# A change to a kernel

A Trainium2 kernel in Tile for eight cores. Each change is traced through the code before it is run; then its result is given, and at the end why.

## The inputs

From the reference program:

~~~python
kernel_name = 'mk_decoder_preln_d1_seqx_r4_526f86'
~~~

The reference program's inputs, by name, type and shape, before any split over the cores:

~~~text
x: bfloat16 [4, 512, 512]
ctx_2048: bfloat16 [4, 512, 512]
L0_attn_Wq: bfloat16 [512, 512]
L0_attn_Wk: bfloat16 [128, 512]
L0_attn_Wv: bfloat16 [128, 512]
L0_attn_Wo: bfloat16 [512, 512]
L0_ffn_w_gate: bfloat16 [2048, 512]
L0_ffn_w_up: bfloat16 [2048, 512]
L0_ffn_w_down: bfloat16 [512, 2048]
~~~

## The kernel

This version passes the check below. Lines that stand in the diff are not repeated here, as marked.

~~~python
import numpy as np
from concourse import bass, mybir
# ... lines 3 to 8 stand in the diff
GROUPS = [list(range(8))]
NEG = -1e30
MAGIC = 12582912.0
EPS = 1e-5
def input_shard_spec():
    c8 = ("core_a", "core_b", "hbm")
    return {
        "x": (("core_a", "core_b"), None, None),
        "ctx_2048": (("core_a", "core_b"), None, None),
        "L0_ffn_w_gate": (c8, None),
        "L0_ffn_w_up": (c8, None),
        "L0_ffn_w_down": (None, c8),
    }
def kernel(tc, ins, outs):
    nc = tc.nc
    out = outs[0]
    V, S, G, T_ = nc.vector, nc.scalar, nc.gpsimd, nc.tensor
    from contextlib import ExitStack
    with ExitStack() as es:
        cp = es.enter_context(tc.sbuf_pool(name="const", bufs=1))
# ... lines 29 to 37 stand in the diff
                out=xn[:, t], in_=ins["x"][0, t * 128:(t + 1) * 128, :])
        wnat = {}
        for n, q in (("L0_attn_Wq", nc.sync), ("L0_attn_Wk", nc.scalar), ("L0_attn_Wv", nc.scalar)):
            o = ins[n].shape[0]
            wnat[n] = cp.tile([128, o // 128, 512], BF, name=n)
            q.dma_start(out=wnat[n][:], in_=ins[n][:, :].rearrange("(t p) i -> p t i", p=128))
        fw = cp.tile([128, 3, 1024], BF, name="fw")
        nc.scalar.dma_start(out=fw[:, 0].rearrange("p (t i) -> p t i", t=2),
                            in_=ins["L0_ffn_w_gate"][:, :].rearrange("(t p) i -> p t i", p=128))
        nc.sync.dma_start(out=fw[:, 1].rearrange("p (t i) -> p t i", t=2),
                          in_=ins["L0_ffn_w_up"][:, :].rearrange("(t p) i -> p t i", p=128))
        nc.scalar.dma_start(out=fw[:, 2].rearrange("p (t i) -> p t i", t=4),
                            in_=ins["L0_ffn_w_down"][:, :].rearrange("(t p) i -> p t i", p=128))
        wo = cp.tile([128, 4, 512], BF, name="wo")
        nc.sync.dma_start(out=wo[:], in_=ins["L0_attn_Wo"][:, :].rearrange("(t p) i -> p t i", p=128))
        pid = nc.partition_id()
        par = pid % 2
        xo = cp.tile([128, 2, 512], BF, name="xo")
        co = cp.tile([128, 2, 512], BF, name="co")
        for dst, src in ((xo, ins["x"]), (co, ins["ctx_2048"])):
            v = src[0, :, :].rearrange("(t s w p) f -> s w p t f", t=2, s=2, w=2)
            for s in range(2):
                nc.sync.dma_start(out=dst[64 * s:64 * s + 64, :, :], in_=v[s, bass.ds(par, 1)])
        ident = cp.tile([128, 128], BF, name="ident")
        make_identity(nc, ident[:])
        ones = cp.tile([128, 128], F32, name="ones")
        G.memset(ones[:], 1.0)
        nhalf = cp.tile([128, 4], F32, name="nhalf")
# ... lines 66 to 92 stand in the diff
        V.memset(wqT[:], 0.0)
        wkT = cp.tile([128, 4, 8, 32], BF, name="wkT")
        V.memset(wkT[:], 0.0)
        vp = cp.tile([128, 4, 8, 17], BF, name="vp")
        G.memset(vp[:], 1.0)
        vT = cp.tile([128, 2, 4, 2, 65], BF, name="vT")
        G.memset(vT[:], 1.0)
        def layernorm_stats(src, n, tag):
            st = wk.tile([128, n, 6], F32, name="st" + tag)
            mv = wk.tile([128, n, 2], F32, name="mv" + tag)
            rs = wk.tile([128, n], F32, name="rs" + tag)
            for t in range(n):
                V.bn_stats(st[:, t], src(t))
                V.bn_aggr(mv[:, t], st[:, t])
            G.tensor_scalar(rs[:], mv[:, :, 1], EPS, None, ALU.add)
            G.tensor_tensor(rs[:], rs[:], nhalf[:, 0:n], ALU.pow)
            return mv, rs
        xl = cp.tile([128, 4, 512], BF, name="xl")
        xlT = cp.tile([128, 4, 512], BF, name="xlT")
# ... lines 112 to 137 stand in the diff
            pm = ps_m.tile([128, 512], F32, name="mm")
# ... lines 139 to 167 stand in the diff
        junk = w1.tile([128, 1024], BF, name="junk")
        for m in range(3):
            S.activation(junk[:], fw[:, m], ACT.Abs, accum_out=asum[:, m:m + 1])
        pm = ps_m.tile([128, 4], F32, name="mm")
        T_.matmul(pm[:], ones[:], asum[:], start=True, stop=True)
# ... lines 173 to 179 stand in the diff
        wsc = cp.tile([128, 4], F32, name="wsc")
        V.tensor_reduce(wsc[:], tot_all[:].rearrange("p r f -> p f r"), axis=AX.X, op=ALU.add)
        V.tensor_scalar(wsc[:], wsc[:], 1.0 / 1048576.0, EPS, ALU.mult, ALU.add)
        thr = cp.tile([128, 2, 4], F32, name="thr")
        V.tensor_scalar(thr[:, 0], wsc[:], 0.5, None, ALU.mult)
        V.tensor_scalar(thr[:, 1], wsc[:], -0.5, None, ALU.mult)
        wq_all = cp.tile([128, 3, 8, 1024], BF, name="wq_all")
        wq_mine = cp.tile([128, 3, 1024], BF, name="wq_mine")
        for m in range(3):
            if m < 2:
                pt = ps_m.tile([128, 4, 2, 128], BF, name="mm")
                for k in range(4):
                    for ob in range(2):
                        T_.transpose(pt[:, k, ob], fw[:, m, ob * 512 + k * 128:ob * 512 + (k + 1) * 128], ident[:])
            else:
                pt = ps_m.tile([128, 2, 4, 128], BF, name="mm")
# ... lines 196 to 327 stand in the diff
            V.tensor_scalar(xl3[:], x3[:, T], mv[:, 0, 0:1], rs[:, 0:1], ALU.subtract, ALU.mult)
            sc = wk.tile([128, 8], F32, name="sc")
# ... lines 330 to 384 stand in the diff
            ov = out[:, :, :].rearrange("b (t s w p) f -> t s p b w f", t=2, s=2, w=2)
            yv = ya[:].rearrange("p (b w) f -> p b w f", w=2)
            for s in range(2):
                for w in range(2):
                    (nc.sync if s == 0 else nc.scalar).dma_start(out=ov[T, s][:, :, w, :],
                                                                 in_=yv[64 * s:64 * s + 64, :, w, :])
~~~

## The check

Each version is built for the chip and then run in the instruction-level simulator with its race detector on. The run must end, and the outputs must be finite and agree with the reference within bounds. A version can fail by a data race, a semaphore race, a deadlock, NaN or inf, wrong values, a read of memory that it has not written, or a refusal by the build. The simulator fills memory that was never written with NaN and refuses most reads of bytes that still belong to an earlier tile. Tile gives a tile its slot at its first write; tiles of one tag take their slots in the order in which the code first writes them, while other ready work may be reordered; a deadlock over slots is found when the kernel is built.

## Change 1, to the kernel above

~~~diff
--- before.py
+++ after.py
@@ -3,6 +3,7 @@
 from concourse.masks import make_identity
 BF = mybir.dt.bfloat16
 F32 = mybir.dt.float32
+I8 = mybir.dt.int8
 ACT = mybir.ActivationFunctionType
 ALU = mybir.AluOpType
 AX = mybir.AxisListType
@@ -29,9 +30,10 @@
         wk = es.enter_context(tc.sbuf_pool(name="work", bufs=2))
         w1 = es.enter_context(tc.sbuf_pool(name="work1", bufs=1))
         pp = es.enter_context(tc.sbuf_pool(name="probs", bufs=3))
+        ps_x = es.enter_context(tc.psum_pool(name="ps_x", bufs=2))
         ps_s = es.enter_context(tc.psum_pool(name="ps_s", bufs=2))
         ps_o = es.enter_context(tc.psum_pool(name="ps_o", bufs=1))
-        ps_m = es.enter_context(tc.psum_pool(name="ps_m", bufs=2))
+        ps_m = es.enter_context(tc.psum_pool(name="ps_m", bufs=1))
         xn = cp.tile([128, 4, 512], BF, name="xn")
         for t in range(4):
             (nc.sync if t % 2 == 0 else nc.scalar).dma_start(
@@ -66,27 +68,25 @@
         G.memset(nhalf[:], -0.5)
         ones_b = cp.tile([128, 128], BF, name="ones_b")
         G.memset(ones_b[:], 1.0)
-        big = cp.tile([128, 320], BF, name="big")
+        sel = cp.tile([128, 2, 4, 64], BF, name="sel")
+        G.memset(sel[:], 0.0)
+        big = cp.tile([128, 2, 192], BF, name="big")
         G.memset(big[:], 0.0)
-        for t2 in range(2):
-            v = big[64 * t2:64 * t2 + 64, :]
-            G.affine_select(out=v, in_=v, compare_op=ALU.is_ge, fill=NEG, base=128 * t2 + 64,
-                            pattern=[[-1, 320]], channel_multiplier=1)
-        mk = cp.tile([128, 256], BF, name="mk")
-        G.tensor_copy(mk[:], big[:, bass.ds(64 - par * 64, 256)])
-        bigT = cp.tile([128, 128], BF, name="bigT")
-        G.memset(bigT[:], 0.0)
-        G.affine_select(out=bigT[:], in_=bigT[:], compare_op=ALU.is_ge, fill=NEG, base=0,
-                        pattern=[[1, 128]], channel_multiplier=-1)
-        mkT = cp.tile([128, 4, 64], BF, name="mkT")
-        for j in range(4):
-            G.tensor_copy(mkT[:, j], bigT[:, bass.ds(par * 64, 64)])
+        for i in range(4):
+            v = sel[32 * i:32 * i + 32]
+            G.affine_select(out=v, in_=v, compare_op=ALU.not_equal, fill=1.0, base=0,
+                            pattern=[[-32, 2], [0, 4], [1, 64]], channel_multiplier=-1)
+            v = big[32 * i:32 * i + 32]
+            G.affine_select(out=v, in_=v, compare_op=ALU.is_ge, fill=NEG, base=64,
+                            pattern=[[32, 2], [-1, 192]], channel_multiplier=1)
+        mk = cp.tile([128, 2, 128], BF, name="mk")
+        G.tensor_copy(mk[:], big[:, :, bass.ds(64 - par * 64, 128)])
         e16 = cp.tile([1, 4, 32], BF, name="e16")
         G.memset(e16[:], 0.0)
         G.memset(e16[:, :, 16:17], 1.0)
         onerow = cp.tile([1, 512], BF, name="onerow")
         G.memset(onerow[:], 1.0)
-        mxh = [cp.tile([128, 2, 4, 4, 32], BF, name="mxh%d" % T) for T in range(2)]
+        mxh = [cp.tile([128, 2, 2, 2, 4, 32], BF, name="mxh%d" % T) for T in range(2)]
         for T in range(2):
             G.memset(mxh[T][:], 0.0)
         wqT = cp.tile([128, 4, 4, 8, 32], BF, name="wqT")
@@ -112,26 +112,26 @@
         for t in range(4):
             mv, rs = layernorm_stats(lambda _: xn[:, t], 1, "a")
             V.tensor_scalar(xl[:, t], xn[:, t], mv[:, 0, 0:1], rs[:, 0:1], ALU.subtract, ALU.mult)
-            pt = ps_m.tile([128, 4, 128], BF, name="mm")
+            pt = ps_x.tile([128, 4, 128], BF, name="x")
             for k in range(4):
                 T_.transpose(pt[:, k], xl[:, t, k * 128:(k + 1) * 128], ident[:])
             V.tensor_copy(xlT[:, :, t * 128:(t + 1) * 128], pt[:])
         for k in range(4):
-            pt = ps_m.tile([128, 4, 128], BF, name="mm")
+            pt = ps_x.tile([128, 4, 128], BF, name="x")
             for ob in range(4):
                 T_.transpose(pt[:, ob], wnat["L0_attn_Wq"][:, ob, k * 128:(k + 1) * 128], ident[:])
-            V.tensor_copy(wqT[:, k, :, :, 0:16].rearrange("p j g d -> p g j d"),
+            S.copy(wqT[:, k, :, :, 0:16].rearrange("p j g d -> p g j d"),
                           pt[:].rearrange("p b (g j d) -> p (b g) j d", g=2, j=4))
-        pt = ps_m.tile([128, 4, 128], BF, name="mm")
+        pt = ps_x.tile([128, 4, 128], BF, name="x")
         for k in range(4):
             T_.transpose(pt[:, k], wnat["L0_attn_Wk"][:, 0, k * 128:(k + 1) * 128], ident[:])
-        V.tensor_copy(wkT[:, :, :, 0:16], pt[:].rearrange("p k (g d) -> p k g d", d=16))
+        S.copy(wkT[:, :, :, 0:16], pt[:].rearrange("p k (g d) -> p k g d", d=16))
         wvT = cp.tile([128, 4, 128], BF, name="wvT")
-        pt = ps_m.tile([128, 4, 128], BF, name="mm")
+        pt = ps_x.tile([128, 4, 128], BF, name="x")
         for k in range(4):
             T_.transpose(pt[:, k], wnat["L0_attn_Wv"][:, 0, k * 128:(k + 1) * 128], ident[:])
-        V.tensor_copy(wvT[:], pt[:])
-        qT = [cp.tile([128, 4, 256], BF, name="qT%d" % s) for s in range(2)]
+        S.copy(wvT[:], pt[:])
+        qT = [cp.tile([128, 4, 4, 64], BF, name="qT%d" % s) for s in range(2)]
         kT = [cp.tile([128, 512], BF, name="kT%d" % s) for s in range(2)]
         own = xlT[:].rearrange("p k (t w q) -> p k t w q", t=4, w=2)
         for s in range(2):
@@ -139,29 +139,157 @@
             for k in range(4):
                 T_.matmul(pm[:], wkT[:, k, 4 * s:4 * s + 4, :], xlT[:, k, :], start=(k == 0), stop=False)
             T_.matmul(pm[:], e16[:].rearrange("p c d -> p (c d)"), onerow[:], start=False, stop=True)
-            V.tensor_copy(kT[s][:], pm[:])
-            for j in range(4):
-                pm = ps_m.tile([128, 4, 64], F32, name="mm")
-                for k in range(4):
-                    T_.matmul(pm[:], wqT[:, k, j, 4 * s:4 * s + 4, :], own[:, k, :, bass.ds(par, 1), :],
-                              start=(k == 0), stop=(k == 3))
-                V.tensor_copy(qT[s][:, j, :], pm[:].rearrange("p t q -> p (t q)"))
+            S.copy(kT[s][:], pm[:])
+            for jp in range(2):
+                pm = ps_x.tile([128, 2, 4, 64], F32, name="x")
+                for jj in range(2):
+                    for k in range(4):
+                        T_.matmul(pm[:, jj], wqT[:, k, 2 * jp + jj, 4 * s:4 * s + 4, :], own[:, k, :, bass.ds(par, 1), :],
+                                  start=(k == 0), stop=(k == 3))
+                (V.tensor_copy if jp else S.copy)(qT[s][:, :, 2 * jp:2 * jp + 2, :].rearrange("p t j q -> p j t q"), pm[:])
         pm = ps_m.tile([128, 4, 128], F32, name="mm")
         for t in range(4):
             for k in range(4):
                 T_.matmul(pm[:, t], xlT[:, k, t * 128:(t + 1) * 128], wvT[:, k], start=(k == 0), stop=(k == 3))
-        V.tensor_copy(vp[:, :, :, 0:16], pm[:].rearrange("p t (g d) -> p t g d", d=16))
+        S.copy(vp[:, :, :, 0:16], pm[:].rearrange("p t (g d) -> p t g d", d=16))
         woT = cp.tile([128, 4, 512], BF, name="woT")
         for k in range(4):
-            pt = ps_m.tile([128, 4, 128], BF, name="mm")
+            pt = ps_x.tile([128, 4, 128], BF, name="x")
             for ob in range(4):
                 T_.transpose(pt[:, ob], wo[:, ob, k * 128:(k + 1) * 128], ident[:])
-            V.tensor_copy(woT[:, k].rearrange("p (b o) -> p b o", b=4), pt[:])
+            S.copy(woT[:, k].rearrange("p (b o) -> p b o", b=4), pt[:])
         for T in range(2):
-            pt = ps_m.tile([128, 4, 128], BF, name="mm")
+            pt = ps_x.tile([128, 4, 128], BF, name="x")
             for nb in range(4):
                 T_.transpose(pt[:, nb], co[:, T, nb * 128:(nb + 1) * 128], ident[:])
-            V.tensor_copy(vT[:, T, :, :, 0:64], pt[:].rearrange("p n (h c) -> p n h c", h=2))
+            S.copy(vT[:, T, :, :, 0:64], pt[:].rearrange("p n (h c) -> p n h c", h=2))
+        def max_pass(T, s):
+            for t2 in range(2):
+                t = 2 * T + t2
+                W = (t + 1) * 128
+                npk = 2 if t < 2 else 1
+                for jp0 in range(0, 2, npk):
+                    for c in range(4):
+                        r = slice(32 * c, 32 * c + 32)
+                        st = ps_x.tile([128, npk, W], F32, name="x")
+                        for i in range(npk):
+                            T_.matmul(st[:, i], qT[s][r, t, 2 * (jp0 + i):2 * (jp0 + i) + 2, :], kT[s][r, 0:W],
+                                      start=True, stop=False)
+                            for rb in range(2):
+                                T_.matmul(st[:, i, W - 128:W], sel[r, rb, 0:2, :], mk[r, rb, :],
+                                          start=False, stop=(rb == 1))
+                        V.tensor_reduce(mxh[T][:, s, t2, jp0:jp0 + npk, c, 16], st[:], axis=AX.X, op=ALU.max, negate=True)
+            q2 = wk.tile([128, 2, 4, 64], BF, name="q2_%d" % s)
+            pt = ps_m.tile([128, 4, 128], BF, name="mm")
+            for t2 in range(2):
+                for jp in range(2):
+                    T_.transpose(pt[:, t2 * 2 + jp], mxh[T][:, s, t2, jp].rearrange("p c d -> p (c d)"), ident[:])
+            V.tensor_tensor(q2[:].rearrange("p t j q -> p (t j q)"), pt[:].rearrange("p a b -> p (a b)"),
+                            qT[s][:, 2 * T:2 * T + 2].rearrange("p t j q -> p (t j q)"), ALU.add)
+            return q2
+        def exp_pass(T, s, q2, on):
+            ot = ps_o.tile([128, 4, 4, 17], F32, name="o")
+            first = True
+            for c in range(4):
+                g = 4 * s + c
+                r = slice(32 * c, 32 * c + 32)
+                prs = []
+                for k0 in range(0, 2 * T + 2, 2):
+                    st = ps_s.tile([128, 1024], F32, name="s")
+                    pr = pp.tile([128, 1024], BF, name="p")
+                    diag = k0 == 2 * T
+                    q = q2[r].rearrange("p t j q -> p j t q")
+                    T_.matmul(st[:, 0:512], kT[s][r, k0 * 128:(k0 + 1) * 128], q, start=True, stop=not diag)
+                    if diag:
+                        for rb in range(2):
+                            T_.matmul(st[:, 0:512].rearrange("p (j t q) -> p j t q", j=4, t=2)[:, :, 0, :],
+                                      mk[r, rb, :], sel[r, rb], start=False, stop=(rb == 1))
+                        T_.matmul(st[:, 512:768], kT[s][r, (k0 + 1) * 128:(k0 + 2) * 128], q2[r, 1], start=True, stop=False)
+                        for rb in range(2):
+                            T_.matmul(st[:, 512:768], mk[r, rb, :], sel[r, rb], start=False, stop=(rb == 1))
+                    else:
+                        T_.matmul(st[:, 512:1024], kT[s][r, (k0 + 1) * 128:(k0 + 2) * 128], q, start=True, stop=True)
+                    n = 768 if diag else 1024
+                    S.activation(pr[:, 0:n], st[:, 0:n], ACT.Exp, scale=0.25)
+                    prs.append(pr)
+                for j in range(4):
+                    for kt in range(2 * T + 1):
+                        p0 = (kt % 2) * 512 + j * 128
+                        T_.matmul(ot[:, c, j, :], prs[kt // 2][:, p0:p0 + 128], vp[:, kt, g, :],
+                                  start=first, stop=False, skip_group_check=True)
+                        first = False
+                for j in range(4):
+                    p0 = 512 + j * 64
+                    T_.matmul(ot[64:128, c, j, :], prs[-1][:, p0:p0 + 64], vp[:, 2 * T + 1, g, :],
+                              start=False, stop=True, skip_group_check=True)
+            ov = ot[:].rearrange("p c j d -> p (c j) d")
+            rr = wk.tile([128, 16], F32, name="rr")
+            V.reciprocal(rr[:], ov[:, :, 16])
+            V.tensor_tensor(on[:, s * 256:(s + 1) * 256].rearrange("p (a d) -> p a d", d=16), ov[:, :, 0:16],
+                            rr[:].unsqueeze(2).to_broadcast([128, 16, 16]), ALU.mult)
+        def attn_out(T, on):
+            pt = ps_m.tile([128, 4, 128], BF, name="mm")
+            for k in range(4):
+                T_.transpose(pt[:, k], on[:, k * 128:(k + 1) * 128], ident[:])
+            oT = wk.tile([128, 4, 128], BF, name="oT")
+            S.copy(oT[:], pt[:])
+            pm = ps_m.tile([128, 512], F32, name="mm")
+            for k in range(4):
+                T_.matmul(pm[:], oT[:, k], woT[:, k], start=(k == 0), stop=(k == 3))
+            x2 = wk.tile([128, 512], F32, name="x2")
+            V.tensor_tensor(x2[:], pm[:], xo[:, T], ALU.add)
+            mv, rs = layernorm_stats(lambda _: x2[:], 1, "b")
+            qx = wk.tile([128, 512], BF, name="qx")
+            V.tensor_scalar(qx[:], x2[:], mv[:, 0, 0:1], rs[:, 0:1], ALU.subtract, ALU.mult)
+            return x2, qx
+        x3 = cp.tile([128, 2, 512], F32, name="x3")
+        def xattn(T, x2, qx):
+            rn = wk.tile([128, 4, 2, 64], BF, name="rn")
+            dgs = []
+            for hh in range(2):
+                r = slice(64 * hh, 64 * hh + 64)
+                nm = wk.tile([128, 4], F32, name="nm")
+                dg = wk.tile([128, 4, 128], BF, name="dg")
+                for mb in range(4):
+                    st = ps_x.tile([128, 512], F32, name="x")
+                    T_.matmul(st[:], qx[r, mb * 128:(mb + 1) * 128], co[r, T, :], start=True, stop=True)
+                    V.tensor_reduce(nm[:, mb:mb + 1], st[:], axis=AX.X, op=ALU.max, negate=True)
+                    G.tensor_scalar(dg[:, mb], ident[:], nm[:, mb:mb + 1], None, ALU.mult)
+                dgs.append(dg)
+            for hh in range(2):
+                r = slice(64 * hh, 64 * hh + 64)
+                dg = dgs[hh]
+                prs = []
+                for half in range(2):
+                    st = ps_s.tile([128, 1024], F32, name="s")
+                    pr = pp.tile([128, 1024], BF, name="p")
+                    for n2 in range(2):
+                        nb = 2 * half + n2
+                        T_.matmul(st[:, n2 * 512:(n2 + 1) * 512], co[r, T, nb * 128:(nb + 1) * 128], qx[r, :],
+                                  start=True, stop=False)
+                    for n2 in range(2):
+                        T_.matmul(st[:, n2 * 512:(n2 + 1) * 512], ones_b[:], dg[:], start=False, stop=True)
+                    S.activation(pr[:], st[:], ACT.Exp, scale=0.125)
+                    prs.append(pr)
+                ot = ps_o.tile([128, 4, 65], F32, name="o")
+                for mb in range(4):
+                    for nb in range(4):
+                        p0 = (nb % 2) * 512 + mb * 128
+                        T_.matmul(ot[:, mb], prs[nb // 2][:, p0:p0 + 128], vT[:, T, nb, hh],
+                                  start=(nb == 0), stop=(nb == 3))
+                rx = wk.tile([128, 4], F32, name="rx")
+                V.reciprocal(rx[:], ot[:, :, 64])
+                V.tensor_tensor(rn[:, :, hh], ot[:, :, 0:64], rx[:].unsqueeze(2).to_broadcast([128, 4, 64]), ALU.mult)
+            pt = ps_m.tile([128, 4, 128], BF, name="mm")
+            for mb in range(4):
+                T_.transpose(pt[:, mb], rn[:, mb].rearrange("p h c -> p (h c)"), ident[:])
+            V.tensor_tensor(x3[:, T], x2[:], pt[:].rearrange("p a b -> p (a b)"), ALU.add)
+        on0 = wk.tile([128, 512], BF, name="on")
+        q2a = [max_pass(0, s) for s in range(2)]
+        for s in range(2):
+            exp_pass(0, s, q2a[s], on0)
+        x20, qx0 = attn_out(0, on0)
+        q2b0 = max_pass(1, 0)
         fwT = cp.tile([128, 3, 1024], BF, name="fwT")
         asum = cp.tile([128, 4], F32, name="asum")
         G.memset(asum[:], 0.0)
@@ -173,7 +301,7 @@
         tot = cp.tile([128, 4], F32, name="tot")
         V.tensor_copy(tot[:], pm[:])
         tot_all = cp.tile([128, 8, 4], F32, name="tot_all")
-        with tc.collective(replica_groups=GROUPS, shared_outs=[tot_all[:]], sems=1) as cc:
+        with tc.collective(replica_groups=GROUPS, shared_outs=[tot_all[:]], sems=1, stream="tot") as cc:
             (recv,) = cc.sems
             inc = cc.remote_dma_broadcast_einops(tot_all[:], tot[:], remote_sem=recv, repeat="R p f -> S p R f")
             cc.wait_inc(recv, inc, acquire=[tot_all[:]])
@@ -196,132 +324,23 @@
                 for ii in range(2):
                     for ob in range(4):
                         T_.transpose(pt[:, ii, ob], fw[:, m, ob * 256 + ii * 128:ob * 256 + (ii + 1) * 128], ident[:])
-            V.tensor_copy(fwT[:, m], pt[:].rearrange("p a b c -> p (a b c)"))
+            S.copy(fwT[:, m], pt[:].rearrange("p a b c -> p (a b c)"))
         for m in range(3):
             neg = w1.tile([128, 1024], BF, name="neg")
             V.tensor_scalar(neg[:], fwT[:, m], thr[:, 1, m:m + 1], None, ALU.is_lt)
             V.scalar_tensor_tensor(wq_mine[:, m], fwT[:, m], thr[:, 0, m:m + 1], neg[:], ALU.is_gt, ALU.subtract)
-            with tc.collective(replica_groups=GROUPS, shared_outs=[wq_all[:, m]], sems=1) as cc:
+            with tc.collective(replica_groups=GROUPS, shared_outs=[wq_all[:, m]], sems=1, stream="w%d" % m) as cc:
                 (recv,) = cc.sems
                 inc = cc.remote_dma_broadcast_einops(wq_all[:, m], wq_mine[:, m], remote_sem=recv,
                                                      repeat="R p f -> S p R f")
                 cc.wait_inc(recv, inc, acquire=[wq_all[:, m]])
-        x3 = cp.tile([128, 2, 512], F32, name="x3")
-        rr = cp.tile([128, 2, 2, 16], F32, name="rr")
-        rx = cp.tile([128, 2, 2, 4], F32, name="rx")
-        for T in range(2):
-            for g in range(8):
-                s, c = g // 4, g % 4
-                r0 = 32 * c
-                W = 256 * (T + 1)
-                nj = 4 // (T + 1)
-                for j0 in range(0, 4, nj):
-                    st = ps_s.tile([128, nj, W], F32, name="s")
-                    for j in range(nj):
-                        T_.matmul(st[:, j], qT[s][r0:r0 + 32, j0 + j, T * 128:(T + 1) * 128], kT[s][r0:r0 + 32, 0:W],
-                                  start=True, stop=False)
-                        T_.matmul(st[:, j, W - 256:W], ident[:], mk[:], start=False, stop=True)
-                    V.tensor_reduce(mxh[T][:, s, j0:j0 + nj, c, 16], st[:], axis=AX.X, op=ALU.max, negate=True)
-            q2 = [wk.tile([128, 4, 128], BF, name="q2_%d" % s) for s in range(2)]
-            for s in range(2):
-                pt = ps_m.tile([128, 4, 128], BF, name="mm")
-                for j in range(4):
-                    T_.transpose(pt[:, j], mxh[T][:, s, j].rearrange("p c d -> p (c d)"), ident[:])
-                V.tensor_tensor(q2[s][:], pt[:], qT[s][:, :, T * 128:(T + 1) * 128], ALU.add)
-            on = wk.tile([128, 512], BF, name="on")
-            for s in range(2):
-                ot = ps_o.tile([128, 4, 4, 17], F32, name="o")
-                for c in range(4):
-                    g = 4 * s + c
-                    r0 = 32 * c
-                    chunks = [[0, 1]] if T == 0 else [[0, 1], [2, 3]]
-                    prs = []
-                    for ch in chunks:
-                        st = ps_s.tile([128, 1024], F32, name="s")
-                        pr = pp.tile([128, 1024], BF, name="p")
-                        diag = ch[1] == 2 * T + 1
-                        for i, kt in enumerate(ch):
-                            q = q2[s][r0:r0 + 32]
-                            n = 512
-                            if kt == 2 * T + 1:
-                                q, n = q[:, :, 64:128], 256
-                            T_.matmul(st[:, i * 512:i * 512 + n], kT[s][r0:r0 + 32, kt * 128:(kt + 1) * 128], q,
-                                      start=True, stop=(kt < 2 * T))
-                            if kt == 2 * T:
-                                T_.matmul(st[:, i * 512:i * 512 + n].rearrange("p (j t q) -> p j t q", j=4, t=2)[:, :, 0, :],
-                                          ident[:], mkT[:], start=False, stop=True)
-                            elif kt == 2 * T + 1:
-                                T_.matmul(st[:, i * 512:i * 512 + n], ident[:], mkT[:], start=False, stop=True)
-                        n = 768 if diag else 1024
-                        S.activation(pr[:, 0:n], st[:, 0:n], ACT.Exp, scale=0.25)
-                        prs.append(pr)
-                    for j in range(4):
-                        for kt in range(2 * T + 2):
-                            pr = prs[kt // 2]
-                            if kt < 2 * T + 1:
-                                p0 = (kt % 2) * 512 + j * 128
-                                T_.matmul(ot[:, c, j, :], pr[:, p0:p0 + 128], vp[:, kt, g, :],
-                                          start=(kt == 0), stop=(kt == 2 * T))
-                            else:
-                                p0 = 512 + j * 64
-                                T_.matmul(ot[64:128, c, j, :], pr[:, p0:p0 + 64], vp[:, kt, g, :],
-                                          start=False, stop=True, skip_group_check=True)
-                ov = ot[:].rearrange("p c j d -> p (c j) d")
-                V.reciprocal(rr[:, T, s], ov[:, :, 16])
-                V.tensor_tensor(on[:, s * 256:(s + 1) * 256].rearrange("p (a d) -> p a d", d=16), ov[:, :, 0:16],
-                                rr[:, T, s].unsqueeze(2).to_broadcast([128, 16, 16]), ALU.mult)
-            pt = ps_m.tile([128, 4, 128], BF, name="mm")
-            for k in range(4):
-                T_.transpose(pt[:, k], on[:, k * 128:(k + 1) * 128], ident[:])
-            oT = wk.tile([128, 4, 128], BF, name="oT")
-            V.tensor_copy(oT[:], pt[:])
-            pm = ps_m.tile([128, 512], F32, name="mm")
-            for k in range(4):
-                T_.matmul(pm[:], oT[:, k], woT[:, k], start=(k == 0), stop=(k == 3))
-            x2 = wk.tile([128, 512], F32, name="x2")
-            V.tensor_tensor(x2[:], pm[:], xo[:, T], ALU.add)
-            mv, rs = layernorm_stats(lambda _: x2[:], 1, "b")
-            qx = wk.tile([128, 512], BF, name="qx")
-            V.tensor_scalar(qx[:], x2[:], mv[:, 0, 0:1], rs[:, 0:1], ALU.subtract, ALU.mult)
-            rn = wk.tile([128, 4, 2, 64], BF, name="rn")
-            for hh in range(2):
-                r0 = 64 * hh
-                nm = wk.tile([128, 4], F32, name="nm")
-                for half in range(2):
-                    st = ps_s.tile([128, 2, 512], F32, name="s")
-                    for m2 in range(2):
-                        mb = half * 2 + m2
-                        T_.matmul(st[:, m2], qx[r0:r0 + 64, mb * 128:(mb + 1) * 128], co[r0:r0 + 64, T, :],
-                                  start=True, stop=True)
-                    V.tensor_reduce(nm[:, 2 * half:2 * half + 2], st[:], axis=AX.X, op=ALU.max, negate=True)
-                dg = wk.tile([128, 4, 128], BF, name="dg")
-                for mb in range(4):
-                    V.tensor_scalar(dg[:, mb], ident[:], nm[:, mb:mb + 1], None, ALU.mult)
-                prs = []
-                for half in range(2):
-                    st = ps_s.tile([128, 1024], F32, name="s")
-                    pr = pp.tile([128, 1024], BF, name="p")
-                    for n2 in range(2):
-                        nb = 2 * half + n2
-                        T_.matmul(st[:, n2 * 512:(n2 + 1) * 512], co[r0:r0 + 64, T, nb * 128:(nb + 1) * 128],
-                                  qx[r0:r0 + 64, :], start=True, stop=False)
-                        for mb in range(4):
-                            T_.matmul(st[:, n2 * 512 + mb * 128:n2 * 512 + (mb + 1) * 128], ones_b[:], dg[:, mb],
-                                      start=False, stop=(mb == 3))
-                    S.activation(pr[:], st[:], ACT.Exp, scale=0.125)
-                    prs.append(pr)
-                ot = ps_o.tile([128, 4, 65], F32, name="o")
-                for mb in range(4):
-                    for nb in range(4):
-                        T_.matmul(ot[:, mb], prs[nb // 2][:, (nb % 2) * 512 + mb * 128:(nb % 2) * 512 + mb * 128 + 128],
-                                  vT[:, T, nb, hh], start=(nb == 0), stop=(nb == 3))
-                V.reciprocal(rx[:, T, hh], ot[:, :, 64])
-                V.tensor_tensor(rn[:, :, hh], ot[:, :, 0:64],
-                                rx[:, T, hh].unsqueeze(2).to_broadcast([128, 4, 64]), ALU.mult)
-            pt = ps_m.tile([128, 4, 128], BF, name="mm")
-            for mb in range(4):
-                T_.transpose(pt[:, mb], rn[:, mb], ident[:])
-            V.tensor_tensor(x3[:, T], x2[:], pt[:].rearrange("p a b -> p (a b)"), ALU.add)
+        xattn(0, x20, qx0)
+        q2b1 = max_pass(1, 1)
+        on1 = wk.tile([128, 512], BF, name="on")
+        exp_pass(1, 0, q2b0, on1)
+        exp_pass(1, 1, q2b1, on1)
+        x21, qx1 = attn_out(1, on1)
+        xattn(1, x21, qx1)
         for T in range(2):
             mv, rs = layernorm_stats(lambda _: x3[:, T], 1, "c")
             xl3 = wk.tile([128, 512], F32, name="xl3")
@@ -330,55 +349,65 @@
             V.tensor_reduce(sc[:, 0:1], xl3[:], axis=AX.X, op=ALU.max, apply_absolute_value=True)
             V.tensor_scalar(sc[:, 1:2], sc[:, 0:1], 1.0 / 127.0, EPS, ALU.mult, ALU.add)
             V.reciprocal(sc[:, 2:3], sc[:, 1:2])
-            xq32 = wk.tile([128, 512], F32, name="xq32")
+            xq8 = wk.tile([128, 512], I8, name="xq8")
             xq = wk.tile([128, 512], BF, name="xq")
-            V.tensor_scalar(xq32[:], xl3[:], sc[:, 2:3], MAGIC, ALU.mult, ALU.add)
-            V.tensor_scalar(xq[:], xq32[:], MAGIC, 127.0, ALU.subtract, ALU.min)
+            V.tensor_scalar(xq8[:], xl3[:], sc[:, 2:3], None, ALU.mult)
+            V.tensor_copy(xq[:], xq8[:])
             V.tensor_scalar(sc[:, 3:4], sc[:, 1:2], wsc[:, 0:1], 0.5, ALU.mult, ALU.mult)
-            V.tensor_scalar(sc[:, 4:5], sc[:, 1:2], wsc[:, 1:2], sc[:, 3:4], ALU.mult, ALU.mult)
+            V.scalar_tensor_tensor(sc[:, 4:5], sc[:, 1:2], wsc[:, 1:2], sc[:, 3:4], ALU.mult, ALU.mult)
             pt = ps_m.tile([128, 4, 128], BF, name="mm")
             for k in range(4):
                 T_.transpose(pt[:, k], xq[:, k * 128:(k + 1) * 128], ident[:])
             xqT = wk.tile([128, 4, 128], BF, name="xqT")
-            V.tensor_scalar(xqT[:], pt[:], -128.0, 127.0, ALU.max, ALU.min)
-            hh_ = w1.tile([128, 2048], F32, name="h")
-            mx = wk.tile([128, 4], F32, name="mx")
+            S.copy(xqT[:], pt[:])
+            h = wk.tile([128, 4, 512], BF, name="h")
+            am = wk.tile([128, 512], BF, name="am")
             for oc in range(4):
-                st = ps_s.tile([128, 2, 512], F32, name="s")
+                gu = []
                 for m in range(2):
+                    if T == 0:
+                        st = ps_x.tile([128, 512], F32, name="x")
+                    elif m == 0:
+                        st2 = ps_s.tile([128, 2, 512], F32, name="s")
+                        st = st2[:, 0]
+                    else:
+                        st = st2[:, 1]
                     w = wq_all[:, m].rearrange("p r (k o) -> p k r o", k=4)
                     for k in range(4):
-                        T_.matmul(st[:, m], xqT[:, k], w[:, k, 2 * oc:2 * oc + 2, :], start=(k == 0), stop=(k == 3))
+                        T_.matmul(st[:], xqT[:, k], w[:, k, 2 * oc:2 * oc + 2, :], start=(k == 0), stop=(k == 3))
+                    gu.append(st)
                 th = wk.tile([128, 512], F32, name="th")
-                S.activation(th[:], st[:, 0], ACT.Tanh, scale=sc[:, 3:4])
+                S.activation(th[:], gu[0][:], ACT.Tanh, scale=sc[:, 3:4])
                 a = wk.tile([128, 512], F32, name="a")
-                V.scalar_tensor_tensor(a[:], th[:], 1.0, st[:, 0], ALU.add, ALU.mult)
-                V.scalar_tensor_tensor(hh_[:, oc * 512:(oc + 1) * 512], a[:], sc[:, 4:5], st[:, 1], ALU.mult, ALU.mult)
-                V.tensor_reduce(mx[:, oc:oc + 1], hh_[:, oc * 512:(oc + 1) * 512], axis=AX.X, op=ALU.max,
-                                apply_absolute_value=True)
-            V.tensor_reduce(sc[:, 5:6], mx[:], axis=AX.X, op=ALU.max)
+                V.scalar_tensor_tensor(a[:], th[:], 1.0, gu[0][:], ALU.add, ALU.mult)
+                V.scalar_tensor_tensor(h[:, oc], a[:], sc[:, 4:5], gu[1][:], ALU.mult, ALU.mult)
+                if oc == 1:
+                    G.tensor_tensor(am[:], h[:, 0], h[:, 1], ALU.abs_max)
+                elif oc > 1:
+                    G.tensor_tensor(am[:], am[:], h[:, oc], ALU.abs_max)
+            V.tensor_reduce(sc[:, 5:6], am[:], axis=AX.X, op=ALU.max, apply_absolute_value=True)
             V.tensor_scalar(sc[:, 6:7], sc[:, 5:6], 1.0 / 127.0, EPS, ALU.mult, ALU.add)
             V.reciprocal(sc[:, 7:8], sc[:, 6:7])
             dsc = wk.tile([128, 1], F32, name="dsc")
             V.tensor_scalar(dsc[:], sc[:, 6:7], wsc[:, 2:3], None, ALU.mult)
-            hq = w1.tile([128, 2048], BF, name="hq")
-            hqT = w1.tile([128, 16, 128], BF, name="hqT")
+            hqT = wk.tile([128, 16, 128], BF, name="hqT")
+            pm = ps_o.tile([128, 512], F32, name="o")
             for oc in range(4):
-                sl = slice(oc * 512, (oc + 1) * 512)
-                V.tensor_scalar(hh_[:, sl], hh_[:, sl], sc[:, 7:8], MAGIC, ALU.mult, ALU.add)
-                V.tensor_scalar(hq[:, sl], hh_[:, sl], MAGIC, 127.0, ALU.subtract, ALU.min)
+                h8 = wk.tile([128, 512], I8, name="h8")
+                hq = wk.tile([128, 512], BF, name="hq")
+                V.tensor_scalar(h8[:], h[:, oc], sc[:, 7:8], None, ALU.mult)
+                (G if oc % 2 else V).tensor_copy(hq[:], h8[:])
                 pt = ps_m.tile([128, 4, 128], BF, name="mm")
                 for k in range(4):
-                    T_.transpose(pt[:, k], hq[:, oc * 512 + k * 128:oc * 512 + (k + 1) * 128], ident[:])
-                V.tensor_scalar(hqT[:, oc * 4:oc * 4 + 4], pt[:], -128.0, 127.0, ALU.max, ALU.min)
-            pm = ps_o.tile([128, 512], F32, name="o")
-            for i in range(16):
-                T_.matmul(pm[:], hqT[:, i], wq_all[:, 2, i // 2, (i % 2) * 512:(i % 2) * 512 + 512],
-                          start=(i == 0), stop=(i == 15))
+                    T_.transpose(pt[:, k], hq[:, k * 128:(k + 1) * 128], ident[:])
+                S.copy(hqT[:, oc * 4:oc * 4 + 4], pt[:])
+                for i in range(oc * 4, oc * 4 + 4):
+                    T_.matmul(pm[:], hqT[:, i], wq_all[:, 2, i // 2, (i % 2) * 512:(i % 2) * 512 + 512],
+                              start=(i == 0), stop=(i == 15))
             y = wk.tile([128, 512], BF, name="y")
             V.scalar_tensor_tensor(y[:], pm[:], dsc[:], x3[:, T], ALU.mult, ALU.add)
             ya = w1.tile([128, 8, 512], BF, name="ya")
-            with tc.collective(replica_groups=GROUPS, shared_outs=[ya[:]], sems=1) as cc:
+            with tc.collective(replica_groups=GROUPS, shared_outs=[ya[:]], sems=1, stream="y%d" % T) as cc:
                 (recv,) = cc.sems
                 inc = cc.remote_dma_broadcast_einops(ya[:], y[:], remote_sem=recv, repeat="R p f -> S p R f")
                 cc.wait_inc(recv, inc, acquire=[ya[:]])
~~~

### Trace

**Step 1. Hunks in order.**
- `I8` is added.
- Pools: `ps_x` with two buffers is new, and `ps_m` drops to one.
- - Masks: `sel`, `big` [128,2,192] and `mk` [128,2,128] replace `big`, `mk`, `bigT` and `mkT`. `mxh` becomes [128,2,2,2,4,32].
- Front: transposes move to tag `x`, many evacuations move to `S.copy`, and `qT` becomes [128,4,4,64].
- - Attention is split into `max_pass`, `exp_pass`, `attn_out` and `xattn`, called before and after the weight stages.
- Collectives gain `stream=` names.
- FFN: int8 rounding, bf16 `h`, a GpSimd `abs_max`, `ps_x` or `ps_s` for gate/up, and down matmuls inside the `oc` loop.

**Step 2. PSUM space.** `ps_x` is 2 banks. `ps_s` has tiles of 1024 fp32, so 2 × 2 = 4 banks. `ps_o` is 1 and `ps_m` is 1. The sum is 8, exactly what a partition has. The largest tag `x` tile: `[128, npk, W]` gives 2×256×4 = 2048 bytes at t=1, 1×384×4 = 1536 at t=2 and 2048 at t=3. `[128,2,4,64]` F32 is 2048 bytes. `ot` is 272×4 = 1088 bytes. All fit.

**Step 3. Mask values.** Is the bias causal? For each 32-row slice, `big` keeps 0 where 64 + p + 32rb − n' ≥ 0. The copy takes n' = n + 64 − 64par, so the kept set is n ≤ p + 32rb + 64par. `sel` puts 1.0 where q = p + 32rb. The product over rb = 0,1 therefore picks, for query q, the row n ≤ q + 64par. `own` gives the query position t·128 + par·64 + q, so this is the causal diagonal block. The slice-relative channel index agrees with the old code's base 128·t2+64 on a 64-row slice. Slice end: 64+128 = 192 at par=0, inside 192. `sel` and `big` are memset before the selects. The unmatched products are 0·(−1e30) = 0, finite.

**Step 4. `qT` layout.** `pm[:, jj]` holds (t,q) for j = 2jp+jj, and the copy writes `p t j q -> p j t q`, so [128,2,4,64] matches on both sides. The second `start=True` in the bank comes at jj=1; it clears bits of jj=0, but that group has had its last k. It only overwrites its own columns, so the finished sum stays.

**Step 5. `max_pass`.** T=0, s=0, t=0: W=128, npk=2, jp0=0. Stationary `qT[s][r, 0, 0:2, :]` is 32×128, output rows are (jj,q). Mask: `sel[r, rb, 0:2, :]` 32×128 against `mk[r, rb, :]` 32×128, onto columns W−128:W, whose bits were set by the score matmul, so it adds. At i=1 a start clears the bank's bits after i=0 is complete. Middle, t=2: W=384, npk=1, jp0 = 0 then 1. Last, t=3: W=512, mask on 384:512.

Do row tiles share a bank? The Trainium skill's PSUM page warns about two row tiles writing one bank at once. Each `c` allocates a fresh `st`; two slots mean c=2 reuses c=0's bank only after the `V.tensor_reduce` that reads it. Within one `st` every matmul uses the same `r`. That closes it.

The reduce writes `mxh[T][:, s, t2, jp0:jp0+npk, c, 16]`, [128,npk]. The transpose puts (c d) on partitions and (jj q) on columns at index t2·2+jp, so flat order is t2, jp, jj, q, which is `t j q` of `q2`. Row 16 of `qT` is zero from the `wqT` memset, and row 16 of `kT` is one through `e16`, so the subtraction of the maximum works. All other `mxh` columns are zeros from the memset.

**Step 6. `exp_pass`, accumulation bits.** Only the first matmul into `ot` has `start=first`; it covers 128 partitions, so it clears the bank in all four quadrants. Does c=0, j=1, kt=0 with start False add to stale data? Its columns' bits are clear, so it overwrites and sets them. T=1, c=3, j=3: kt=0 overwrites, kt=1,2 add, then the 64:128 matmul of kt=3 adds on set bits. All 272 columns get written before `V.reciprocal`. Partitions 0:64 never see a stop flag, but the PSUM page says stop has no observable effect, and the group check is skipped on these matmuls.

**Step 7. `exp_pass`, scores.** q is `p j t q`, 512 columns. On the diagonal the mask adds to the t=0 view, [128,4,64], matched by `sel[r, rb]`. The second block uses `q2[r, 1]`, 256 columns in order j,q, read as p0 = 512 + 64j. Exp reads 0:768, all written. With T=1, k0=0 fills 1024. Column j·128 holds (t,q), so ot rows are (t,q), matching `xo` and `co`.

**Step 8. Slots and deadlock.** With one `ps_m` buffer, does any holder need a later `mm`? In `attn_out`, `pt` is read by `S.copy(oT)` before `pm` is written. In the FFN, `pt` ends in `S.copy` into `hqT`, while `pm` is in `ps_o`. `xattn` keeps two `dg` alive in a two-buffer pool and writes no third until the next call, after both are read. `p` has three slots and at most two live per group. At T=0 the FFN holds two `x` tiles, gate and up, both consumed in the same `oc`. `q2_0` and `q2_1` are written twice each with two slots; `on`, `x2`, `qx` likewise. No cycle appears.

**Step 9. `xattn`.** Both score matmuls open their own banks, then `ones_b` × `dg[:]` adds 512 columns to each. `nm` and `dg` are SBUF, so the GpSimd multiply touches no PSUM. The old code also mixed 64-row and 128-row operands in one bank. What orders those? The 64-row tile and the full array overlap in rows, so they are not two disjoint row tiles. Closed on that.

**Step 10. FFN.** `xq8`: |xl3|/(max/127 + 1e-5) stays below 127, so no saturation. Rounding of fp32 to int8: the Trainium skill does not say; round to nearest would match MAGIC. bf16 `h` shifts a few quantized values by one step, a small error. `am` is written at oc=1 from `h` 0 and 1, then extended; the absolute-value reduce ends it. GpSimd operands are all in SBUF. Down matmuls: i = 0..3 in oc=0, 12..15 in oc=3; start at i=0, stop at 15, each after its `hqT` slice. At T=1 `st2[:, 0]` and `st2[:, 1]` are separate banks.

**Step 11. Collectives.** `tot`, `w0` to `w2`, `y0`, `y1` now run under names. Destinations `wq_all[:, m]` are disjoint. `ya` has one slot, so y1's destination must await y0's stores; `shared_outs` names it, and the tile's slot is released only after its readers. Each collective keeps its own `recv` and waits for `inc`. How streams allocate semaphores is not printed.

**Step 12. SBUF.** `hqT` doubles by 4 KiB and `h` stays at 8 KiB in two bf16 buffers, while `hq`, `xq32` and the old mask tiles shrink or go; growth is small.

**Step 13. Weighing.** No fault was followed to an end. The riskiest new access is the start-False writes into `ot`, closed by `start=first` over all 128 partitions. Residual risk lies in int8 rounding and the named streams. A pass is forecast.

Verdict before the run: it passes the check (chance of passing: 77 in 100).

### Result

The version was refused by the build.

~~~text
AssertionError: tensor_tensor on nc.gpsimd: abs_max with in0 dt.bfloat16, in1 dt.bfloat16 and out dt.bfloat16 has no Pool-engine datapath: with a floating-point out the Pool engine runs only pow, or add, subtract and mult on floating-point inputs (neuron-cc: NCC_IBIR766 "the Pool engine only supports pow/add/subtract/mult for float TensorTensor", or NCC_IXCG966 / NCC_IXCG083 when in0 is a 32- or 64-bit integer); use nc.vector.tensor_tensor
~~~

## Trying a fix

The message names a `tensor_tensor` on `nc.gpsimd` with `abs_max`, both inputs and the output bf16. With a floating-point output the Pool engine runs only pow, or add, subtract and mult. Change 1 makes `h` and `am` BF tiles and adds `G.tensor_tensor(am[:], h[:, 0], h[:, 1], ALU.abs_max)` for `oc == 1`, which is met first at T=0. The form `G.tensor_tensor(am[:], am[:], h[:, oc], ALU.abs_max)` for `oc > 1` has the same dtypes and would be refused next. A repair can supply the same per-element maximum of magnitudes on an engine that has the operation. The message names `nc.vector.tensor_tensor`, so both lines move to `V`. The printed `G.tensor_tensor` with `ALU.pow` is allowed. Replacing the operation by a signed maximum would lose large negative values, so `abs_max` stays.

~~~diff
--- before.py
+++ after.py
@@ -383,7 +383,7 @@
                 V.scalar_tensor_tensor(h[:, oc], a[:], sc[:, 4:5], gu[1][:], ALU.mult, ALU.mult)
                 if oc == 1:
-                    G.tensor_tensor(am[:], h[:, 0], h[:, 1], ALU.abs_max)
+                    V.tensor_tensor(am[:], h[:, 0], h[:, 1], ALU.abs_max)
                 elif oc > 1:
-                    G.tensor_tensor(am[:], am[:], h[:, oc], ALU.abs_max)
+                    V.tensor_tensor(am[:], am[:], h[:, oc], ALU.abs_max)
             V.tensor_reduce(sc[:, 5:6], am[:], axis=AX.X, op=ALU.max, apply_absolute_value=True)
             V.tensor_scalar(sc[:, 6:7], sc[:, 5:6], 1.0 / 127.0, EPS, ALU.mult, ALU.add)
~~~

Both refused operations now run on the engine that the message names, with the same operands, tiles and order, so no space total or slot count changes. `am` still covers all four `oc` blocks before the reduce. Code behind the refusal was never built: the int8 conversions, the GpSimd copy of `h8`, and the collectives named `y0` and `y1`. Int8 rounding and the unstopped half of `ot` also remain untested in the run. A pass is more likely than not. Chance of passing: 74 in 100.

The patched version stopped with an error in the simulator.

~~~text
concourse.bass_interp.WorkerFailure: Worker process crashed during simulation: 4 (exit code 1), 6 (exit code 1), 8 (exit code 1)
Worker 4 raised NotImplementedError: DVE TensorTensor wait:S[DVE_88]>=149 out=[dt.bfloat16@am_1499_set:[[512, 128], [1, 512]]] in=[dt.bfloat16@h_1498_set:[[2048, 128], [1, 512]], dt.bfloat16@h_1498_set+512:[[2048, 128], [1, 512]]] op=AluOpType.abs_max  update:S[DVE_88]++1 layer=timed_kernel: abs_max has no VectorE implementation on trn2 (neuron-cc rejects it); use GpSimd
(The other workers' errors are in this exception's `raised`, and on stderr.)
~~~

### A second try, on top of the first

The first try ended the build's refusal, but its patch fell short: the Vector engine lacks the operation too, although the build's message recommended it. Worker 4 now stops at a DVE TensorTensor with `op=AluOpType.abs_max`, output `am_1499`, inputs `h_1498` and `h_1498` at offset 512, a row of 2048 elements. That is `V.tensor_tensor(am[:], h[:, 0], h[:, 1], ALU.abs_max)` at `oc == 1`. This message points back to GpSimd, which the first one excluded for floating-point output. So bf16 `abs_max` between two tensors has no engine here. A repair needs the row's largest magnitude without that operation. `V.tensor_reduce` with `apply_absolute_value=True` gives it, as for `sc[:, 0:1]`: one maximum per `oc` into a [128,4] tile `mx`, then a maximum over the four. The bf16 `h` and the rest of the change stay.

~~~diff
--- before.py
+++ after.py
@@ -362,5 +362,5 @@
             S.copy(xqT[:], pt[:])
             h = wk.tile([128, 4, 512], BF, name="h")
-            am = wk.tile([128, 512], BF, name="am")
+            mx = wk.tile([128, 4], F32, name="mx")
             for oc in range(4):
                 gu = []
@@ -382,9 +382,6 @@
                 V.scalar_tensor_tensor(a[:], th[:], 1.0, gu[0][:], ALU.add, ALU.mult)
                 V.scalar_tensor_tensor(h[:, oc], a[:], sc[:, 4:5], gu[1][:], ALU.mult, ALU.mult)
-                if oc == 1:
-                    V.tensor_tensor(am[:], h[:, 0], h[:, 1], ALU.abs_max)
-                elif oc > 1:
-                    V.tensor_tensor(am[:], am[:], h[:, oc], ALU.abs_max)
-            V.tensor_reduce(sc[:, 5:6], am[:], axis=AX.X, op=ALU.max, apply_absolute_value=True)
+                V.tensor_reduce(mx[:, oc:oc + 1], h[:, oc], axis=AX.X, op=ALU.max, apply_absolute_value=True)
+            V.tensor_reduce(sc[:, 5:6], mx[:], axis=AX.X, op=ALU.max)
             V.tensor_scalar(sc[:, 6:7], sc[:, 5:6], 1.0 / 127.0, EPS, ALU.mult, ALU.add)
             V.reciprocal(sc[:, 7:8], sc[:, 6:7])
~~~

No `abs_max` between tensors remains in the printed lines. All four columns of `mx` are written before the second reduce, and the largest bf16 magnitude is kept exactly in fp32. SBUF use falls, because [128,4] fp32 replaces [128,512] bf16. The simulator had got as far as the FFN at T=0 on worker 4. The int8 rounding, the `y0` and `y1` exchanges, T=1 and the comparison with the reference are still ahead and may hide a fault. Chance of passing: 82 in 100.

The patched version passed the check.

The run confirms that the Vector reduces, one per `oc` and one over `mx`, replace `abs_max`; the patched version was not run on a chip. The patch cures the fault. It gives up the GpSimd share of the maximum; the bf16 `h` stays. The first forecast says "Both refused operations", but the message refuses one call. It also counts "the int8 conversions" as behind the refusal, but those of `xq8` at T=0 stand before the refused line. The second says of "The int8 rounding" that it is "still ahead", but `xq8` at T=0 comes before the stopped instruction; `h8` was ahead.

## Why change 1 failed

With a floating-point output, a `tensor_tensor` on the Pool engine runs only `pow`, or add, subtract and mult on floating-point inputs. The rule comes from the build's message. The second rule comes from the simulator's: on trn2 the Vector engine has no `tensor_tensor` with `abs_max` either. Before the change these lines were protected because the row maximum was a `V.tensor_reduce` with `apply_absolute_value=True`, which needs neither.

On a chip. The build refuses this version, so no program exists and nothing reaches a chip.

The trace in hindsight. Step 10 went wrong. It wrote "GpSimd operands are all in SBUF" and treated that as enough, after following the order in which `am` is written. That tests memory only; whether Pool supports `ALU.abs_max` on bfloat16 was assumed. The printed code made it a question: the GpSimd `tensor_tensor` in `layernorm_stats` uses `ALU.pow`, and each printed absolute maximum of the earlier kernel was a Vector reduce. So `abs_max` was new to that engine in the printed code.

Step 3 says "The product over rb = 0,1" picks the row. The two matmuls accumulate, so it is their sum; the causal set it derives still holds.

The bank counts of step 2 and the byte counts that step 12 prints for `hqT` and `h` recount correctly. Its words that the old mask tiles "shrink or go" do not hold for all of them: `big` grows from 640 to 768 bytes per partition and `mk` stays at 512, while only `bigT` and `mkT` go. Step 11 says that each collective "waits for `inc`"; as written, `cc.wait_inc` holds no engine, and this core's later accesses to the buffers in `acquire=` wait for the count. The int8 rounding left open in step 10 stands unchanged in the patched version, which passed. The trace named no second fault.

To carry over. When a change puts a floating-point `tensor_tensor` on the Pool engine, check the operation itself against the few that Pool accepts (pow, add, subtract, mult), not only that its operands are in SBUF; before moving it to the Vector engine, check that this engine has it too, which for `abs_max` on trn2 it does not.
